# Rebalancing the low-part subtraction of the attention probabilities between VectorE and GpSimd, and moving the query low-part step on GpSimd

A Trainium2 kernel in raw Bass, reviewed for correctness before it was run.

## The reference

~~~python
import numpy as np
import jax
import jax.numpy as jnp
def _softmax(x, axis=-1):
    return jax.nn.softmax(x, axis=axis)
def _gelu(x):
    return jax.nn.gelu(x, approximate=True)
def _silu(x):
    return jax.nn.silu(x)
def _sigmoid(x):
    return jax.nn.sigmoid(x)
def _layernorm(x, axis=-1, eps=1e-05):
    m = jnp.mean(x, axis=axis, keepdims=True)
    v = jnp.var(x, axis=axis, keepdims=True)
    return (x - m) / jnp.sqrt(v + eps)
def _scatter_add(tgt, idx, src, axis=0):
    return tgt.at[idx].add(src)
def _segment_sum(src, seg, n):
    return jax.ops.segment_sum(src, seg, n)
kernel_name = 'mk_adaln_d1_jaxref_r8_e971c3'
def setup_inputs(seed: int=0):
    np.random.seed(seed)
    _w = jnp.asarray
    def _L0_attn_setup():
        import jax, jax.numpy as jnp
        import numpy as np
        B, S, HID = (1, 256, 256)
        H = 16
        Q_LORA, KV_LORA = (96, 64)
        D_NOPE, D_ROPE, D_V = (128, 64, 128)
        D_QK = D_NOPE + D_ROPE
        THETA = 10000.0
        EPS = 1e-06
        def _rms_norm(x, w, eps=EPS):
            var = jnp.mean(x * x, axis=-1, keepdims=True)
            return x * jax.lax.rsqrt(var + eps) * w
        def _rotate_half(x):
            x1 = x[..., ::2]
            x2 = x[..., 1::2]
            return jnp.stack((-x2, x1), axis=-1).reshape(x.shape)
        def _rope_cache(seq_len, dim, theta=THETA):
            inv_freq = 1.0 / theta ** (jnp.arange(0, dim, 2, dtype=jnp.float32) / dim)
            pos = jnp.arange(seq_len, dtype=jnp.float32)
            freqs = jnp.outer(pos, inv_freq)
            emb = jnp.concatenate((freqs, freqs), -1)
            return (jnp.cos(emb), jnp.sin(emb))
        def _apply_rope(x, cos, sin):
            cos = cos[None, None]
            sin = sin[None, None]
            return x * cos + _rotate_half(x) * sin
        key = jax.random.key(seed)
        ks = jax.random.split(key, 8)
        s = lambda fin: 1.0 / np.sqrt(fin)
        return {'x': jax.random.normal(ks[0], (B, S, HID), jnp.float32), 'w_qa': jax.random.normal(ks[1], (HID, Q_LORA), jnp.float32) * s(HID), 'q_a_norm_w': jnp.ones((Q_LORA,), jnp.float32), 'w_qb': jax.random.normal(ks[2], (Q_LORA, H * D_QK), jnp.float32) * s(Q_LORA), 'w_kva': jax.random.normal(ks[3], (HID, KV_LORA + D_ROPE), jnp.float32) * s(HID), 'kv_a_norm_w': jnp.ones((KV_LORA,), jnp.float32), 'w_kvb': jax.random.normal(ks[4], (KV_LORA, H * (D_NOPE + D_V)), jnp.float32) * s(KV_LORA), 'w_o': jax.random.normal(ks[5], (H * D_V, HID), jnp.float32) * s(H * D_V)}
    _L0_attn_in = _L0_attn_setup()
    def _L0_ffn_setup():
        import jax, jax.numpy as jnp
        import numpy as np
        B, S, D = (4, 256, 256)
        E, K, M = (8, 2, 128)
        key = jax.random.key(seed)
        k0, k1, k2, k3, k4 = jax.random.split(key, 5)
        d_scale = D ** (-0.5)
        m_scale = M ** (-0.5)
        return {'x': jax.random.normal(k0, (B, S, D), jnp.float32), 'w_gate': jax.random.normal(k1, (D, E), jnp.float32) * d_scale, 'wi_0': jax.random.normal(k2, (E, D, M), jnp.float32) * d_scale, 'wi_1': jax.random.normal(k3, (E, D, M), jnp.float32) * d_scale, 'wo': jax.random.normal(k4, (E, M, D), jnp.float32) * m_scale}
    _L0_ffn_in = _L0_ffn_setup()
    _L0_c = _w((lambda *s: np.random.randn(*s).astype(np.float32) * 0.05)(1, 256))
    _L0_wmod = _w((lambda *s: np.random.randn(*s).astype(np.float32) * 0.05)(256, 6 * 256) * 256 ** (-0.5))
    _d = {'L0_attn_x': _L0_attn_in['x'], 'L0_attn_w_qa': _L0_attn_in['w_qa'], 'L0_attn_q_a_norm_w': _L0_attn_in['q_a_norm_w'], 'L0_attn_w_qb': _L0_attn_in['w_qb'], 'L0_attn_w_kva': _L0_attn_in['w_kva'], 'L0_attn_kv_a_norm_w': _L0_attn_in['kv_a_norm_w'], 'L0_attn_w_kvb': _L0_attn_in['w_kvb'], 'L0_attn_w_o': _L0_attn_in['w_o'], 'L0_ffn_w_gate': _L0_ffn_in['w_gate'], 'L0_ffn_wi_0': _L0_ffn_in['wi_0'], 'L0_ffn_wi_1': _L0_ffn_in['wi_1'], 'L0_ffn_wo': _L0_ffn_in['wo'], 'L0_c': _L0_c, 'L0_wmod': _L0_wmod}
    _x0 = _d['L0_attn_x']
    _d['L0_attn_x'] = jax.random.normal(jax.random.fold_in(jax.random.key(seed), 1), (1, 2048, 256), dtype=_x0.dtype)
    del _x0
    return _d
def reference(L0_attn_x, L0_attn_w_qa, L0_attn_q_a_norm_w, L0_attn_w_qb, L0_attn_w_kva, L0_attn_kv_a_norm_w, L0_attn_w_kvb, L0_attn_w_o, L0_ffn_w_gate, L0_ffn_wi_0, L0_ffn_wi_1, L0_ffn_wo, L0_c, L0_wmod):
    def _L0_attn_ref(x, w_qa, q_a_norm_w, w_qb, w_kva, kv_a_norm_w, w_kvb, w_o):
        import jax, jax.numpy as jnp
        import numpy as np
        B, S, HID = (1, 256, 256)
        H = 16
        Q_LORA, KV_LORA = (96, 64)
        D_NOPE, D_ROPE, D_V = (128, 64, 128)
        D_QK = D_NOPE + D_ROPE
        THETA = 10000.0
        EPS = 1e-06
        def _rms_norm(x, w, eps=EPS):
            var = jnp.mean(x * x, axis=-1, keepdims=True)
            return x * jax.lax.rsqrt(var + eps) * w
        def _rotate_half(x):
            x1 = x[..., ::2]
            x2 = x[..., 1::2]
            return jnp.stack((-x2, x1), axis=-1).reshape(x.shape)
        def _rope_cache(seq_len, dim, theta=THETA):
            inv_freq = 1.0 / theta ** (jnp.arange(0, dim, 2, dtype=jnp.float32) / dim)
            pos = jnp.arange(seq_len, dtype=jnp.float32)
            freqs = jnp.outer(pos, inv_freq)
            emb = jnp.concatenate((freqs, freqs), -1)
            return (jnp.cos(emb), jnp.sin(emb))
        def _apply_rope(x, cos, sin):
            cos = cos[None, None]
            sin = sin[None, None]
            return x * cos + _rotate_half(x) * sin
        b, seq, _ = x.shape
        q = _rms_norm(x @ w_qa, q_a_norm_w) @ w_qb
        q = q.reshape(b, seq, H, D_QK).transpose(0, 2, 1, 3)
        q_nope, q_rope = (q[..., :D_NOPE], q[..., D_NOPE:])
        kv = x @ w_kva
        c_kv, k_rope = (kv[..., :KV_LORA], kv[..., KV_LORA:])
        kv_up = _rms_norm(c_kv, kv_a_norm_w) @ w_kvb
        kv_up = kv_up.reshape(b, seq, H, D_NOPE + D_V).transpose(0, 2, 1, 3)
        k_nope, v = (kv_up[..., :D_NOPE], kv_up[..., D_NOPE:])
        cos, sin = _rope_cache(seq, D_ROPE)
        q_rope = _apply_rope(q_rope, cos, sin)
        k_rope = _apply_rope(k_rope[:, None], cos, sin)
        k_rope = jnp.broadcast_to(k_rope, (b, H, seq, D_ROPE))
        q_full = jnp.concatenate((q_nope, q_rope), -1)
        k_full = jnp.concatenate((k_nope, k_rope), -1)
        scale = 1.0 / np.sqrt(D_QK)
        scores = jnp.einsum('bhsd,bhtd->bhst', q_full, k_full) * scale
        mask = jnp.tril(jnp.ones((seq, seq), bool))
        scores = jnp.where(mask[None, None], scores, jnp.finfo(scores.dtype).min)
        attn = jax.nn.softmax(scores, axis=-1)
        out = jnp.einsum('bhst,bhtd->bhsd', attn, v)
        out = out.transpose(0, 2, 1, 3).reshape(b, seq, H * D_V)
        return out @ w_o
    def _L0_ffn_ref(x, w_gate, wi_0, wi_1, wo):
        import jax, jax.numpy as jnp
        import numpy as np
        B, S, D = (4, 256, 256)
        E, K, M = (8, 2, 128)
        b, s, d = x.shape
        e = w_gate.shape[1]
        xf = x.reshape(-1, d)
        logits = jnp.dot(xf, w_gate)
        top_logits, top_idx = jax.lax.top_k(logits, K)
        weights = jax.nn.softmax(top_logits, axis=-1)
        flat_idx = top_idx.reshape(-1)
        sort_order = jnp.argsort(flat_idx)
        token_ids = sort_order // K
        sorted_x = jnp.take(xf, token_ids, axis=0)
        group_sizes = jnp.bincount(flat_idx, length=E).astype(jnp.int32)
        h0 = jax.lax.ragged_dot(sorted_x, wi_0, group_sizes)
        h1 = jax.lax.ragged_dot(sorted_x, wi_1, group_sizes)
        inter = jax.nn.silu(h0) * h1
        out_sorted = jax.lax.ragged_dot(inter, wo, group_sizes)
        unsort = jnp.argsort(sort_order)
        out = jnp.take(out_sorted, unsort, axis=0).reshape(-1, K, d)
        out = jnp.einsum('tkd,tk->td', out, weights)
        return out.reshape(b, s, d)
    x = L0_attn_x
    mod = (_silu(L0_c) @ L0_wmod).reshape(L0_c.shape[0], 6, 1, -1)
    sa, ca, ga, sb, cb, gb = (mod[:, 0], mod[:, 1], mod[:, 2], mod[:, 3], mod[:, 4], mod[:, 5])
    ga = (2 * (ga >= 0) - 1) * jnp.maximum(jnp.abs(ga), 0.25)
    gb = (2 * (gb >= 0) - 1) * jnp.maximum(jnp.abs(gb), 0.25)
    h = _layernorm(x, axis=-1) * (1 + ca) + sa
    x = x + ga * _L0_attn_ref(h, L0_attn_w_qa, L0_attn_q_a_norm_w, L0_attn_w_qb, L0_attn_w_kva, L0_attn_kv_a_norm_w, L0_attn_w_kvb, L0_attn_w_o)
    h = _layernorm(x, axis=-1) * (1 + cb) + sb
    x = x + gb * _L0_ffn_ref(h, L0_ffn_w_gate, L0_ffn_wi_0, L0_ffn_wi_1, L0_ffn_wo)
    return x
_drawn_inputs = setup_inputs
def setup_inputs(seed=0):
    import zlib
    import numpy as np
    out = dict(_drawn_inputs(seed))
    spreads = {'L0_attn_q_a_norm_w': (1.0, 0.6), 'L0_attn_kv_a_norm_w': (1.0, 0.6)}
    factors = {}
    for name, (base, spread) in spreads.items():
        noise = np.random.default_rng([zlib.crc32(name.encode()), seed]).standard_normal(out[name].shape)
        drawn = base * np.exp(spread * noise) if base else spread * noise
        out[name] = jnp.asarray(drawn.astype(out[name].dtype))
    for name, factor in factors.items():
        out[name] = (out[name] * factor).astype(out[name].dtype)
    return out
~~~

## The kernel before

This version passed the check below.

Parts that the change does not touch are left out, as marked.

~~~python
import math
from contextlib import ExitStack
import numpy as np
import concourse.bass as bass
import concourse.mybir as mybir
F32 = mybir.dt.float32
F32R = mybir.dt.float32r
BF16 = mybir.dt.bfloat16
F16 = mybir.dt.float16
U32 = mybir.dt.uint32
ACT = mybir.ActivationFunctionType
ALU = mybir.AluOpType
AXX = mybir.AxisListType.X
P = 128
S, D = 2048, 256
H, QL, KVL = 16, 96, 64
DN, DR, DV = 128, 64, 128
E, M = 8, 128
NT = S // P
NP = H // 2
KD = D // P
BT = 4
NB = NT // BT
BW = BT * P
SCALE = 1.0 / math.sqrt(DN + DR)
LN_EPS, RMS_EPS = 1e-5, 1e-6
MASKED = -1.0e30
P_SHIFT = 10 * math.log(2.0)
NG = NT // BT
ITEMS = [(g + NG * j, h) for g in range(NG) for j in ((0, 1, 2, 3) if g % 2 else (3, 2, 1, 0)) for h in range(2)]
NI = len(ITEMS)
CHUNKS = []
FIRST = []
for _k, (_i, _h) in enumerate(ITEMS):
    FIRST.append(len(CHUNKS))
    for _c in range(_i // 4 + 1):
        CHUNKS.append((_k, _c, min(4, _i + 1 - 4 * _c)))
NC = len(CHUNKS)
FIRST.append(NC)
S_RING, P_RING, PT_RING, MX_RING = 5, 8, 5, 8
assert NC % S_RING == NC % P_RING == NC % PT_RING == NI % MX_RING == 0
CREDIT = 32
ROUNDS = range(2, NI + 2)
PREP = {2 * BT * c + (3 if c % 2 else 2): c for c in range(NG)}
PART_ROUNDS = (0, 1, 2)
ADD_ROUND = 3
PREP_READS = ({"v": 1, "a": 1}, {"v": 1, "a": 1}, {"v": 1})
def chunks_of(item):
    ahead, k = divmod(item, NI)
    return [ahead * NC + s for s in range(FIRST[k], FIRST[k + 1])]
def evac_on_vector(s):
    return s % 4 == 3
def low_on_vector(s):
    return s % 4 == 1
def prep_parts(r):
    return [(c, part) for start, c in PREP.items() for part, after in enumerate(PART_ROUNDS) if start + after == r]
def prep_sums(r):
    return [c for start, c in PREP.items() if start + ADD_ROUND == r]
USES = []
for _r in ROUNDS:
    USES += [("t", s) for s in chunks_of(_r - 1)] + [("q", c, part) for c, part in prep_parts(_r)]
NU = len(USES)
assert NU % 2 == 0
USE = {u: n for n, u in enumerate(USES)}
def use_of(s):
    turn, at = divmod(s - FIRST[1], NC)
    return turn * NU + USE["t", FIRST[1] + at]
def readers(u):
    if u[0] == "q":
        return PREP_READS[u[2]]
    return {"v" if evac_on_vector(u[1]) else "a": 1}
def reads(e, n):
    return sum(readers(u).get(e, 0) for u in USES[:n])
READS = {e: reads(e, NU) for e in "av"}
FIRST_READS = {e: sum(r.get(e, 0) for r in PREP_READS) for e in "av"}
BASE_READS = {e: CREDIT + FIRST_READS[e] + READS[e] - reads(e, NU - FIRST[1]) for e in "av"}
BASE_USES = CREDIT + len(PREP_READS) + FIRST[1]
def lows(e, n):
    return sum(low_on_vector(s) == (e == "v") for s in range(n))
LOWS = {e: lows(e, NC) for e in "vp"}
MANY = [s for s in range(NC) if ITEMS[CHUNKS[s][0]][0] >= 4]
def adaln_block_kernel(nc, x, w_qa, q_norm, w_qb, w_kva, kv_norm, w_kvb, w_o, w_gate, wi_0, wi_1, wo, c, wmod,
                       cos_t, sin_t, cos_k, sin_k, out):
    stack = ExitStack()
    def sb(scope, name, shape, dt=F32):
        return scope.enter_context(nc.sbuf_tensor(name, shape, dt))
    def sem(name):
        return stack.enter_context(nc.semaphore(name))
    with stack:
        bank = [stack.enter_context(nc.psum_tensor(f"bank{n}", [P, BW], F32)) for n in range(8)]
        lat = sb(stack, "lat", [P, NT, H * KVL])
        w_vo = sb(stack, "w_vo", [P, NP, D])
        rowsum = sb(stack, "rowsum", [P, NT, H + 2, 4])
        ident = sb(stack, "ident", [P, P])
        gates = sb(stack, "gates", [P, 2, D])
        modc = sb(stack, "modc", [P, 4, KD])
        neg_half = sb(stack, "neg_half", [P, 2 * BT])
        turnstile = sb(stack, "turnstile", [P, 1])
        attn = ExitStack()
        kt_a_hi = sb(attn, "kt_a_hi", [P, S], F32R)
        kt_a_lo = sb(attn, "kt_a_lo", [P, S], F32R)
        kt_b_hi = sb(attn, "kt_b_hi", [P, S], F32R)
        kt_b_lo = sb(attn, "kt_b_lo", [P, S], F32R)
        ql_hi = sb(attn, "ql_hi", [QL, NG, BT, P], F32R)
        ql_lo = sb(attn, "ql_lo", [QL, NG, BT, P], F32R)
        values = sb(attn, "values", [P, NT, 2 * KVL], F16)
        cos2 = sb(attn, "cos2", [P, S])
        sin2 = sb(attn, "sin2", [P, S])
        ident16 = sb(attn, "ident16", [P, P], BF16)
        mask16 = sb(attn, "mask16", [P, P], BF16)
        wq_dram = nc.dram_tensor("wq_parts", (2, NP + 1, QL, 3 * P), F32, kind="Internal").ap()
        prepare(nc, sb, sem, locals())
        attend(nc, sb, sem, locals())
        attn.close()
        experts(nc, sb, sem, locals())
def prepare(nc, sb, sem, k):
    bank, lat, ident, modc, gates, neg_half = k["bank"], k["lat"], k["ident"], k["modc"], k["gates"], k["neg_half"]
    turnstile = k["turnstile"]
    w_vo, wq_dram, values, ident16, mask16 = k["w_vo"], k["wq_dram"], k["values"], k["ident16"], k["mask16"]
    kt = [(k["kt_a_hi"], k["kt_a_lo"]), (k["kt_b_hi"], k["kt_b_lo"]), (k["ql_hi"], k["ql_lo"])]
    with ExitStack() as own:
        flat = lat[:, :, :].rearrange("p t n -> p (t n)")
        ends = np.cumsum([0, H * (DN + DR), H * (DN + DV), H * D, KD * 6 * D, NT * DR, NT * DR]).tolist()
        wqb, wkvb, wov, wm, ck, sk = (flat[:, a:b] for a, b in zip(ends[:-1], ends[1:]))
        wqb = wqb[0:QL].rearrange("p (h n) -> p h n", h=H)
        wkvb = wkvb[0:KVL].rearrange("p (h n) -> p h n", h=H)
        wov = wov.rearrange("p (h n) -> p h n", h=H)
        wm = wm.rearrange("p (k n) -> p k n", k=KD)
        ck = ck.rearrange("p (t n) -> p t n", t=NT)
        sk = sk.rearrange("p (t n) -> p t n", t=NT)
        xs = sb(own, "xs", [P, NT, D])
        wa = sb(own, "wa", [P, KD, QL + KVL + DR])
        qnw = sb(own, "qnw", [QL, 1])
        kvnw = sb(own, "kvnw", [KVL, 1])
        wqb_t = sb(own, "wqb_t", [P, H, QL])
        wk_t = sb(own, "wk_t", [P, H, KVL])
        wv_t = sb(own, "wv_t", [P, H, KVL])
        wq_hi = sb(own, "wq_hi", [QL, NP, 3 * P], F32R)
        wq_lo = sb(own, "wq_lo", [QL, NP, 3 * P], F32R)
        ccol = sb(own, "ccol", [P, KD])
        csilu = sb(own, "csilu", [P, KD])
        crep = sb(own, "crep", [P, KD, P])
        stats = sb(own, "stats", [P, BT, 6])
        mv = sb(own, "mv", [P, BT, 2])
        rstd = sb(own, "rstd", [P, BT])
        junk = sb(own, "junk", [P, BT, QL + KVL])
        ms = sb(own, "ms", [P, BT, 2])
        rms = sb(own, "rms", [P, BT, 2])
        gate_place, xn_place, ht_place = (w[:, :, :].rearrange("p h n -> p (h n)") for w in (wv_t, wqb_t, wk_t))
        sign = gate_place[:, 0:2 * D].rearrange("p (a n) -> p a n", a=2)
        size = gate_place[:, 2 * D:4 * D].rearrange("p (a n) -> p a n", a=2)
        xn = xn_place[:, 0:BT * D].rearrange("p (t n) -> p t n", t=BT)
        qn = xn_place[:, BT * D:BT * (D + QL)].rearrange("p (t n) -> p t n", t=BT)
        ht = ht_place.rearrange("p (k n) -> p k n", k=KD)
        n_kk = BT * (2 * KVL + DR)
        kk = gate_place[:, 0:n_kk].rearrange("p (t n) -> p t n", t=BT)
        krot = gate_place[:, n_kk:n_kk + BT * DR].rearrange("p (t n) -> p t n", t=BT)
        ld_mod, ld_x, ld_qb, ld_kvb = sem("ld_mod"), sem("ld_x"), sem("ld_qb"), sem("ld_kvb")
        ld_o, ld_a, ld_rope, consts, wq_out = sem("ld_o"), sem("ld_a"), sem("ld_rope"), sem("consts"), sem("wq_out")
        silu_c, crep_ok, mod_mm, mod_ok, gate_ok = (sem(n) for n in ("silu_c", "crep_ok", "mod_mm", "mod_ok", "gate_ok"))
        gate_in, gate_parts, wscaled, wt_mm = sem("gate_in"), sem("gate_parts"), sem("wscaled"), sem("wt_mm")
        wt_a, wt_v, abs_mm, wqh_ok, wql_ok = sem("wt_a"), sem("wt_v"), sem("abs_mm"), sem("wqh_ok"), sem("wql_ok")
        vo_mm, vo_ok = sem("vo_mm"), sem("vo_ok")
        st_ok, mv_ok, var_ok, rstd_ok, xn_ok, xt_mm = (sem(n) for n in ("st_ok", "mv_ok", "var_ok", "rstd_ok", "xn_ok", "xt_mm"))
        ht_ok, a_mm, ms_ok, mse_ok, rms_ok, kk_v, kk_ok, kk_mm, hi_ok, lo_ok, vh_ok, vl_ok = (
            sem(n) for n in ("ht_ok", "a_mm", "ms_ok", "mse_ok", "rms_ok", "kk_v", "kk_ok", "kk_mm", "hi_ok", "lo_ok", "vh_ok", "vl_ok"))
        groups = [("q", g) for g in range(4)] + [("k", g) for g in range(2)] + [("v", g) for g in range(2)]
        def group_out(kind, g):
            if kind == "q":
                return wqb_t[:, 4 * g:4 * g + 4, :], bank[g][:, :].rearrange("p (h n) -> p h n", h=4)[:, :, 0:QL]
            n = 4 + g if kind == "k" else 6 + g
            to = wk_t if kind == "k" else wv_t
            return to[:, 8 * g:8 * g + 8, :], bank[n][:, :].rearrange("p (h n) -> p h n", h=8)
        even, odd = (wqb.rearrange("p (g two) n -> p g two n", two=2)[:, :, :, DN:].rearrange(
            "p g two (i e) -> p g two i e", e=2)[:, :, :, :, e] for e in range(2))
        def pair_cols(w, at, e):
            return w[:, :, at:at + DR].rearrange("p g (i e) -> p g i e", e=2)[:, :, :, e]
        moves = []
        for at, hd in ((KVL, 0), (P, 1)):
            moves += [(at, 0, even[:, :, hd], 1.0), (at, 1, odd[:, :, hd], 1.0)]
        for at, hd in ((2 * P, 1), (2 * P + DR, 0)):
            moves += [(at, 0, odd[:, :, hd], -1.0), (at, 1, even[:, :, hd], 1.0)]
        def block_of(w, n, b):
            return w[:, :, bass.ds(b, 1), :].rearrange("p g a n -> p g (a n)") if n == 2 else w[:, bass.ds(b * BW, BW)]
        def product_of(n):
            return bank[0][0:QL, :].rearrange("p (g n) -> p g n", n=P) if n == 2 else bank[6 + n][:, :]
        def abs_view(w, g, hd):
            at = 0 if hd == 0 else P + DR
            return w[:, 4 * g:4 * g + 4, at:at + KVL], bank[g][0:QL, :].rearrange(
                "p (j two n) -> p j two n", two=2, n=KVL)[:, :, hd, :]
        with nc.Block() as block:
            @block.sync
            def _(sp):
                for kd in range(KD):
                    sp.dma_start(ccol[:, kd:kd + 1], k["c"][0, kd * P:kd * P + P].rearrange("(p a) -> p a", a=1)).then_inc(ld_mod, 16)
                sp.dma_start(wm, k["wmod"].rearrange("(k p) n -> p k n", p=P)).then_inc(ld_mod, 16)
                sp.dma_start(qnw[:, :], k["q_norm"].rearrange("(p a) -> p a", a=1)).then_inc(ld_qb, 16)
                sp.dma_start(wqb, k["w_qb"].rearrange("p (h n) -> p h n", h=H)).then_inc(ld_qb, 16)
                sp.dma_start(wa[:, :, 0:QL], k["w_qa"].rearrange("(k p) n -> p k n", p=P)).then_inc(ld_a, 16)
                sp.dma_start(wa[:, :, QL:], k["w_kva"].rearrange("(k p) n -> p k n", p=P)).then_inc(ld_a, 16)
                sp.dma_start(wov, k["w_o"].rearrange("(h p) n -> p h n", p=P)).then_inc(ld_o, 16)
                sp.wait_ge(wqh_ok, 4 + len(moves))
                sp.wait_ge(wql_ok, 4 + len(moves))
                for part, w in enumerate((wq_hi, wq_lo)):
# ... lines 205 to 368 left out
                last.then_inc(mod_mm, 1)
                pe.wait_ge(crep_ok, KD)
                for j, part in enumerate((2, 5)):
                    for kk_ in range(KD):
                        last = pe.matmul(bank[1][:, j * D:j * D + D], crep[:, kk_, :], wm[:, kk_, part * D:part * D + D],
                                         start=(kk_ == 0), stop=(kk_ == KD - 1))
                last.then_inc(mod_mm, 1)
                pe.wait_ge(consts, 7)
                pe.wait_ge(wscaled, 2)
                pe.wait_ge(mod_ok, 1)
                pe.wait_ge(gate_ok, 1)
                for kind, g in groups:
                    n, step, rows, of = {"q": (g, 4, QL, wqb), "k": (4 + g, 8, KVL, wkvb), "v": (6 + g, 8, KVL, wkvb)}[kind]
                    at = DN if kind == "v" else 0
                    for j in range(step):
                        last = pe.transpose(bank[n][:, j * (BW // step):j * (BW // step) + rows],
                                            of[:, step * g + j, at:at + P], ident[0:rows, 0:rows])
                    last.then_inc(wt_mm, 1)
                pe.wait_ge(wt_a, 4)
                pe.wait_ge(wt_v, 4)
                for g in range(2):
                    for j in range(8):
                        last = pe.matmul(bank[g][0:QL, j * KVL:j * KVL + KVL], wqb_t[:, 8 * g + j, :], wk_t[:, 8 * g + j, :],
                                         start=True, stop=True)
                    last.then_inc(abs_mm, 1)
                pe.wait_ge(ld_o, 16)
                for n in range(NP // 2):
                    for j in range(4):
                        h = 4 * n + j
                        last = pe.matmul(bank[2 + n][(h % 2) * KVL:(h % 2) * KVL + KVL, (j // 2) * D:(j // 2) * D + D],
                                         wv_t[:, h, :], wov[:, h, :], start=True, stop=True)
                    last.then_inc(vo_mm, 1)
                pe.wait_ge(wql_ok, 4 + len(moves))
                pe.wait_ge(vo_ok, NP // 2)
                pe.wait_ge(ld_a, 32)
                with pe.Fori(0, NB) as b:
                    pe.wait_ge(xn_ok, b * BT + BT)
                    for kd in range(KD):
                        for t in range(BT):
                            last = pe.transpose(bank[kd][:, t * P:t * P + P], xn[:, t, kd * P:kd * P + P], ident[:, :])
                        last.then_inc(xt_mm, 1)
                    pe.wait_ge(ht_ok, b * KD + KD)
                    for t in range(BT):
                        for kd in range(KD):
                            last = pe.matmul(bank[2 + t][:, 0:QL + KVL + DR], ht[:, kd, t * P:t * P + P], wa[:, kd, :],
                                             start=(kd == 0), stop=(kd == KD - 1))
                        last.then_inc(a_mm, 1)
                    pe.wait_ge(kk_ok, b + 1)
                    for n, at in enumerate((0, KVL)):
                        for t in range(BT):
                            last = pe.transpose(bank[6 + n][:, t * P:t * P + P], kk[:, t, at:at + P], ident[:, :])
                        last.then_inc(kk_mm, 1)
                    for t in range(BT):
                        last = pe.transpose(bank[0][0:QL, t * P:t * P + P], qn[:, t, :], ident[:, :])
                    last.then_inc(kk_mm, 1)
def attend(nc, sb, sem, k):
    bank, lat, rowsum, ident, wq_dram, values = k["bank"], k["lat"], k["rowsum"], k["ident"], k["wq_dram"], k["values"]
    cos2, sin2, ident16, mask16 = k["cos2"], k["sin2"], k["ident16"], k["mask16"]
    kt_hi, kt_lo = (k["kt_a_hi"], k["kt_b_hi"]), (k["kt_a_lo"], k["kt_b_lo"])
    ql = (k["ql_hi"], k["ql_lo"])
    BEFORE = len(PREP_READS) + FIRST[1]
    s_bank, t_bank, o_bank = bank[0:S_RING], bank[S_RING:S_RING + 2], bank[S_RING + 2]
    with ExitStack() as own:
        wq = [sb(own, f"wq_pair_{p}", [QL, 3 * P], F32R) for p in ("hi", "lo")]
        q_hi = sb(own, "q_hi", [P, 2, 2, BW], F32R)
        q_lo = sb(own, "q_lo", [P, 2, 2, BW], F32R)
        qf = sb(own, "qf", [P, 2, BW])
        qs = sb(own, "qs", [P, BW])
        probs = sb(own, "probs", [P, P_RING, BW])
        pt = sb(own, "pt", [P, PT_RING, BW])
        pt_lo = sb(own, "pt_lo", [P, PT_RING, BW], F16)
        mx = sb(own, "mx", [P, MX_RING, 4])
        nmx = sb(own, "nmx", [P, MX_RING])
        shift = sb(own, "shift", [P, MX_RING])
        wq_in = sem("wq_in")
        q_sum = sem("q_sum")
        q_hi_ok = sem("q_hi_ok")
        q_lo_ok = sem("q_lo_ok")
        sc_done = sem("sc_done")
        chunk_max = sem("chunk_max")
        row_max = sem("row_max")
        max_ok = sem("max_ok")
        exp_done = sem("exp_done")
        use_done = sem("use_done")
        bank_read = {e: sem(f"bank_read_{e}") for e in "av"}
        low_ok = {e: sem(f"low_ok_{e}") for e in "vp"}
        pv_done = sem("pv_done")
        sum_read = sem("sum_read")
        zeroed = sem("zeroed")
        def count(n, turn, per_turn):
            return n if turn is None else turn * per_turn + n
        def wait_read(eng, hp, n):
            for e, steps in readers(USES[n % NU]).items():
                before = reads(e, n % NU) - (READS[e] if n < 0 else 0)
                eng.wait_ge(bank_read[e], count(BASE_READS[e] + before + steps, hp, READS[e]))
        def bank_of(use):
            return t_bank[use % 2]
        def query_products(pe, g, part, use):
            w = [wq[p][:, part * P:part * P + P] for p in range(2)]
            x = [ql[p][:, g].rearrange("p t n -> p (t n)") for p in range(2)]
            for n, (a, b) in enumerate(((0, 0), (0, 1), (1, 0))):
                last = pe.matmul(bank_of(use)[:, :], w[a], x[b], start=(n == 0), stop=(n == 2))
            last.then_inc(use_done, 1)
        ROT, PLAIN = (slice(DR, P), slice(0, DR)), (slice(0, DR), slice(DR, P))
        def query_cosine(dve, g, part, use):
            at = slice(g * BW, g * BW + BW)
            if part < 2:
                rot = ROT[part]
                dve.tensor_tensor(out=qf[rot, part, :], in0=bank_of(use)[rot, :], in1=cos2[rot, at],
                                  op=ALU.mult).then_inc(bank_read["v"], 1)
            else:
                dve.tensor_tensor(out=qs[:, :], in0=bank_of(use)[:, :], in1=sin2[:, at], op=ALU.mult).then_inc(bank_read["v"], 1)
        def query_plain(act, part, use):
            act.activation(qf[PLAIN[part], part, :], bank_of(use)[PLAIN[part], :], ACT.Copy).then_inc(bank_read["a"], 1)
        def query_sum(dve, hd):
            dve.tensor_tensor(out=qf[ROT[hd], hd, :], in0=qf[ROT[hd], hd, :], in1=qs[ROT[hd], :], op=ALU.add).then_inc(q_sum, 1)
        def query_high(act, g, hd, n):
            act.wait_ge(q_sum, n * 2 + (hd + 1))
            act.activation(q_hi[:, g % 2, hd, :], qf[:, hd, :], ACT.Copy).then_inc(q_hi_ok, 1)
        def query_low(pool, g, hd, n):
            pool.wait_ge(q_hi_ok, n * 2 + (hd + 1))
            pool.tensor_tensor(out=q_lo[:, g % 2, hd, :], in0=qf[:, hd, :], in1=q_hi[:, g % 2, hd, :].bitcast(F32),
                               op=ALU.subtract).then_inc(q_lo_ok, 1)
        with nc.Block() as block:
            @block.sync
            def _(sp):
                for part in range(2):
                    sp.dma_start(wq[part][:, :].bitcast(F32), wq_dram[part, 0]).then_inc(wq_in, 16)
                with sp.Fori(0, NP) as hp:
                    sp.wait_ge(use_done, hp * NU + (BASE_USES + USE["q", NG - 2, 2] + 1))
                    for part in range(2):
                        sp.dma_start(wq[part][:, :].bitcast(F32),
                                     wq_dram[part, bass.ds(hp + 1, 1)].rearrange("g p n -> (g p) n")).then_inc(wq_in, 16)
                sp.wait_ge(wq_in, 32 * (NP + 1))
            @block.gpsimd
            def _(pool):
                pool.memset(rowsum[:, :, :, :], 0.0).then_inc(zeroed, 1)
                for hd in range(2):
                    query_low(pool, 0, hd, 0)
                def low_parts(hp, s):
                    wait_read(pool, hp, use_of(s))
                    n = CHUNKS[s % NC][2] * P
                    full = pt[:, s % PT_RING, 0:n]
                    pool.tensor_tensor(out=pt_lo[:, s % PT_RING, 0:n], in0=full, in1=cut(full),
                                       op=ALU.subtract).then_inc(low_ok["p"], 1)
                for s in chunks_of(0):
                    if not low_on_vector(s):
                        low_parts(None, s)
                with pool.Fori(0, NP) as hp:
                    for r in ROUNDS:
                        for c in prep_sums(r - 1):
                            for hd in range(2):
                                query_low(pool, (c + 1) % NG, hd, hp * NG + (c + 1))
                        for s in chunks_of(r - 1):
                            if not low_on_vector(s):
                                low_parts(hp, s)
            @block.scalar
            def _(act):
                act.sem_inc(exp_done, CREDIT)
                act.sem_inc(bank_read["a"], CREDIT)
                act.wait_ge(zeroed, 1)
                for part in range(2):
                    act.wait_ge(use_done, CREDIT + part + 1)
                    query_plain(act, part, part - BEFORE)
                for hd in range(2):
                    query_high(act, 0, hd, 0)
                def exponentials(hp, s):
                    item, c, n = CHUNKS[s % NC]
                    i, h = ITEMS[item]
                    ahead = s // NC
                    act.wait_ge(max_ok, count(ahead * NI + item + 1, hp, NI))
                    if not (hp is None and s < P_RING):
                        act.wait_ge(use_done, count(BASE_USES + use_of(s - P_RING) + 1, hp, NU))
                    act.activation(probs[:, s % P_RING, 0:n * P], s_bank[s % S_RING][:, 0:n * P], ACT.Exp,
                                   bias=shift[:, item % MX_RING:item % MX_RING + 1],
                                   accum_out=rowsum[:, i, h, c:c + 1] if hp is None else
                                   rowsum[:, i, bass.ds(hp * 2 + (2 * ahead + h), 1), c]).then_inc(exp_done, 1)
                def evacuate(hp, s):
                    u, n = use_of(s), CHUNKS[s % NC][2]
                    act.wait_ge(use_done, count(BASE_USES + u + 1, hp, NU))
                    act.wait_ge(pv_done, count(CREDIT + s - PT_RING + 1, hp, NC))
                    act.activation(pt[:, s % PT_RING, 0:n * P], bank_of(u)[:, 0:n * P], ACT.Copy).then_inc(bank_read["a"], 1)
                def round_of(hp, r):
                    moves = [s for s in chunks_of(r - 1) if r >= 1 and not evac_on_vector(s)]
                    for s in moves[:2]:
                        evacuate(hp, s)
                    moves = moves[2:]
                    for s in chunks_of(r):
                        exponentials(hp, s)
                        if moves:
                            evacuate(hp, moves.pop(0))
                    for s in moves:
                        evacuate(hp, s)
                for r in range(2):
                    round_of(None, r)
                with act.Fori(0, NP) as hp:
                    for r in ROUNDS:
                        round_of(hp, r)
                        for c, part in prep_parts(r):
                            if part < 2:
                                use = USE["q", c, part]
                                act.wait_ge(use_done, hp * NU + (BASE_USES + use + 1))
                                act.wait_ge(q_lo_ok, hp * (2 * NG) + (2 * (c + 1)))
                                query_plain(act, part, use)
                        for c in prep_sums(r):
                            for hd in range(2):
                                query_high(act, (c + 1) % NG, hd, hp * NG + (c + 1))
            @block.vector
            def _(dve):
                dve.sem_inc(bank_read["v"], CREDIT)
                dve.sem_inc(sum_read, 1)
                for part in range(3):
                    dve.wait_ge(use_done, CREDIT + part + 1)
                    query_cosine(dve, 0, part, part - BEFORE)
                for e in "va":
                    dve.wait_ge(bank_read[e], CREDIT + FIRST_READS[e])
                for hd in range(2):
                    query_sum(dve, hd)
                def maximum(hp, item):
                    slot, chunks = item % MX_RING, chunks_of(item)
                    for s in chunks:
                        _, c, n = CHUNKS[s % NC]
                        of = s_bank[s % S_RING][:, 0:n * P]
                        dve.wait_ge(sc_done, count(s + 1, hp, NC))
                        if len(chunks) > 1:
                            dve.tensor_reduce(out=mx[:, slot, c:c + 1], in_=of, axis=AXX, op=ALU.max).then_inc(chunk_max, 1)
                        else:
                            dve.tensor_reduce(out=nmx[:, slot:slot + 1], in_=of, axis=AXX, op=ALU.max,
                                              negate=True).then_inc(row_max, 1)
                    if len(chunks) > 1:
                        ahead, s = divmod(chunks[-1], NC)
                        dve.wait_ge(chunk_max, count((ahead * len(MANY) + MANY.index(s) + 1), hp, len(MANY)))
                        dve.tensor_reduce(out=nmx[:, slot:slot + 1], in_=mx[:, slot, 0:len(chunks)], axis=AXX, op=ALU.max,
                                          negate=True).then_inc(row_max, 1)
                    dve.wait_ge(row_max, count(item + 1, hp, NI))
                    dve.tensor_scalar(shift[:, slot:slot + 1], nmx[:, slot:slot + 1], P_SHIFT, None, ALU.add).then_inc(max_ok, 1)
                def move(hp, item):
                    for s in chunks_of(item):
                        u, n = use_of(s), CHUNKS[s % NC][2]
                        full = pt[:, s % PT_RING, 0:n * P]
                        if evac_on_vector(s):
                            dve.wait_ge(use_done, count(BASE_USES + u + 1, hp, NU))
                            dve.wait_ge(pv_done, count(CREDIT + s - PT_RING + 1, hp, NC))
                            dve.tensor_copy(full, bank_of(u)[:, 0:n * P]).then_inc(bank_read["v"], 1)
                        if low_on_vector(s):
                            wait_read(dve, hp, u)
                            dve.tensor_tensor(out=pt_lo[:, s % PT_RING, 0:n * P], in0=full, in1=cut(full),
                                              op=ALU.subtract).then_inc(low_ok["v"], 1)
                for r in range(2):
                    maximum(None, r)
                    if r == 1:
                        move(None, 0)
                with dve.Fori(0, NP) as hp:
                    for r in ROUNDS:
                        maximum(hp, r)
                        for c in prep_sums(r):
                            for hd in range(2):
                                for part in (hd, 2):
                                    wait_read(dve, hp, USE["q", c, part])
                                query_sum(dve, hd)
                        move(hp, r - 1)
                        i, h = ITEMS[r - 2]
                        dve.wait_ge(pv_done, hp * NC + (CREDIT + FIRST[r - 1]))
                        dve.tensor_reduce(out=lat[:, i, bass.ds(hp * (2 * KVL) + h * KVL, KVL)],
                                          in_=o_bank[:, 0:2 * KVL].rearrange("p (a n) -> p n a", a=2), axis=AXX,
                                          op=ALU.add).then_inc(sum_read, 1)
                        for c, part in prep_parts(r):
                            use = USE["q", c, part]
                            dve.wait_ge(q_lo_ok, hp * (2 * NG) + (2 * (c + 1)))
                            dve.wait_ge(use_done, hp * NU + (BASE_USES + use + 1))
                            query_cosine(dve, (c + 1) % NG, part, use)
            @block.tensor
            def _(pe):
                pe.sem_inc(use_done, CREDIT)
                pe.sem_inc(pv_done, CREDIT)
                pe.wait_ge(wq_in, 32)
                for part in range(3):
                    if part == 2:
                        for e in "av":
                            pe.wait_ge(bank_read[e], CREDIT + PREP_READS[0][e])
                    query_products(pe, 0, part, part - BEFORE)
                for e in "av":
                    pe.wait_ge(bank_read[e], CREDIT + FIRST_READS[e])
                def scores(hp, item):
                    i, h = ITEMS[item % NI]
                    g, ahead = i % NG, item // NI
                    tok = (i // NG) * P
                    q = [w[:, g % 2, h, tok:tok + P] for w in (q_hi, q_lo)]
                    if item % (2 * BT) == 0:
                        pe.wait_ge(q_lo_ok, count(2 * (NG * ahead + g + 1), hp, 2 * NG))
                    for s in chunks_of(item):
                        _, c, n = CHUNKS[s % NC]
                        to = s_bank[s % S_RING]
                        cols = max(n * P, 2 * P)
                        at = slice(c * BW, c * BW + cols)
                        keys = [kt_hi[h][:, at], kt_lo[h][:, at]]
                        diagonal = s == chunks_of(item)[-1]
                        pe.wait_ge(exp_done, count(CREDIT + s - S_RING + 1, hp, NC))
                        for m, (a, b) in enumerate(((0, 0), (0, 1), (1, 0))):
                            last = pe.matmul(to[:, 0:cols], q[a], keys[b], start=(m == 0), stop=(m == 2 and not diagonal))
                        if diagonal:
                            last = pe.matmul(to[:, (n - 1) * P:n * P], ident16[:, :], mask16[:, :], start=False, stop=True)
                        last.then_inc(sc_done, 1)
                def transpose(hp, s):
                    u, n = use_of(s), CHUNKS[s % NC][2]
                    pe.wait_ge(exp_done, count(CREDIT + s + 1, hp, NC))
                    if not (hp is None and s < 2):
                        wait_read(pe, hp, u - 2)
# ... lines 677 to 679 left out
                def weigh(hp, s):
                    item, c, n = CHUNKS[s]
                    e = "v" if low_on_vector(s) else "p"
                    pe.wait_ge(low_ok[e], hp * LOWS[e] + lows(e, s + 1))
# ... lines 684 to 697 left out
                with pe.Fori(0, NP) as hp:
                    for r in ROUNDS:
# ... lines 700 to 707 left out
                        for c, part in prep_parts(r):
                            if c == NG - 1 and part == 0:
                                pe.wait_ge(wq_in, hp * 32 + 64)
                            use = USE["q", c, part]
                            wait_read(pe, hp, use - 2)
                            query_products(pe, (c + 1) % NG, part, use)
def cut(a):
    return a.bitcast(BF16).rearrange("p (n e) -> p n e", e=2)[:, :, 1]
def experts(nc, sb, sem, k):
    bank, lat, rowsum, ident, gates = k["bank"], k["lat"], k["rowsum"], k["ident"], k["gates"]
# ... lines 718 to 926 left out
NAMES = ["L0_attn_x", "L0_attn_w_qa", "L0_attn_q_a_norm_w", "L0_attn_w_qb", "L0_attn_w_kva", "L0_attn_kv_a_norm_w",
         "L0_attn_w_kvb", "L0_attn_w_o", "L0_ffn_w_gate", "L0_ffn_wi_0", "L0_ffn_wi_1", "L0_ffn_wo", "L0_c", "L0_wmod"]
def rotary_tables():
    inv = (np.float32(1.0) / np.float32(10000.0) ** (np.arange(0, DR, 2, dtype=np.float32) / np.float32(DR))).astype(np.float32)
    freqs = np.outer(np.arange(S, dtype=np.float32), inv).astype(np.float32)
    emb = np.concatenate((freqs, freqs), -1)
    return np.cos(emb).astype(np.float32), np.sin(emb).astype(np.float32)
def kernel(**inputs):
    import concourse.bacc as bacc
# ... lines 936 to 938 left out
    signs = np.where(np.arange(DR) % 2 == 0, np.float32(-1), np.float32(1))
    grouped = [np.ascontiguousarray(t.reshape(BT, NG, P, DR).transpose(3, 1, 0, 2).reshape(DR, S)) for t in (cos, sin)]
    tables = {"rope_cos_by_feature": grouped[0], "rope_sin_by_feature": grouped[1],
              "rope_cos_by_token": cos, "rope_sin_by_token": sin * signs}
    arrays = {f"in_{n}": np.ascontiguousarray(inputs[n]) for n in NAMES} | tables
    args = [nc.dram_tensor(n, a.shape, mybir.dt.from_np(a.dtype), kind="ExternalInput").ap() for n, a in arrays.items()]
    out = nc.dram_tensor("out_0", (1, S, D), F32, kind="ExternalOutput").ap()
    adaln_block_kernel(nc, *args, out)
    result = run_bass_kernel_spmd(nc, [arrays], core_ids=[0])
    return result.results[0]["out_0"]
~~~

## The change

The attention loop splits each transposed probability chunk into a high part and an fp16 remainder `pt_lo`, and shares the subtraction between the Vector and Pool engines. This version gives Vector a larger share: every third chunk, plus all chunks of the short items with `i < 4`, so that Pool falls behind less. On Pool, the query low parts are issued at the end of the round that forms their sums, after that round's chunk remainders. The wait counts follow from `low_on_vector` through `lows` and `LOWS`.

~~~diff
--- before.py
+++ after.py
@@ -50,9 +50,9 @@
     return [ahead * NC + s for s in range(FIRST[k], FIRST[k + 1])]
 def evac_on_vector(s):
     return s % 4 == 3
 def low_on_vector(s):
-    return s % 4 == 1
+    return s % 3 == 1 or ITEMS[CHUNKS[s % NC][0]][0] < 4
 def prep_parts(r):
     return [(c, part) for start, c in PREP.items() for part, after in enumerate(PART_ROUNDS) if start + after == r]
 def prep_sums(r):
     return [c for start, c in PREP.items() if start + ADD_ROUND == r]
@@ -515,14 +515,14 @@
                     if not low_on_vector(s):
                         low_parts(None, s)
                 with pool.Fori(0, NP) as hp:
                     for r in ROUNDS:
-                        for c in prep_sums(r - 1):
-                            for hd in range(2):
-                                query_low(pool, (c + 1) % NG, hd, hp * NG + (c + 1))
                         for s in chunks_of(r - 1):
                             if not low_on_vector(s):
                                 low_parts(hp, s)
+                        for c in prep_sums(r):
+                            for hd in range(2):
+                                query_low(pool, (c + 1) % NG, hd, hp * NG + (c + 1))
             @block.scalar
             def _(act):
                 act.sem_inc(exp_done, CREDIT)
                 act.sem_inc(bank_read["a"], CREDIT)
~~~

## The check

The check is the build for the chip, then a run in the instruction-level simulator with its race detector on. The run must end, and the outputs must be finite and agree with the reference within bounds. The ways it can end:

A. it passes
B. a data race: two accesses to the same memory (SBUF, PSUM or DRAM) that nothing orders, a PSUM bank conflict among them
C. a semaphore race: a wait that different increments can meet, or an increment or clear that is not ordered with a wait and can change what the wait sees
D. deadlock or hang: instructions wait on each other for ever, whether the build finds the cycle, the simulator stops, or the run times out
E. NaN or inf turns up in an output or on the way
F. wrong values: finite, but they differ from the reference by more than the check allows
G. a read of memory that was never written or still holds another tile's data, or an access out of bounds
H. the build refuses the kernel: no space, an operand or instruction that the hardware rules do not allow, or a check of the builder such as low-precision accumulation
I. the chip stops the program with an error

## The review, before the run

**Sizes.** NG = 4, NI = 32 and NC = 80. Items of group 0 have 4,4,3,3,2,2,1,1 chunks, so FIRST begins 0, 4, 8, 11, 14, 16, 18, 19. The loop runs NP = 8 trips over rounds 2..33.

**Pool order.** Before, `prep_sums(r - 1)` ran at the head of round r. Now `prep_sums(r)` runs at the tail of round r. Sums fall in rounds 5, 14, 21 and 30, so nothing crosses the loop edge and the Pool instruction sequence is the same. `query_low` still waits on `q_hi_ok`. Safe.

**Chunks that Vector both evacuates and subtracts.** The old classes `s % 4 == 3` and `s % 4 == 1` were disjoint; now s = 7 is in both. `wait_read(dve, hp, u)` sits between the copy and the subtraction, so the same-engine read after write is ordered. Safe.

**Bank reads.** `readers` depends on `evac_on_vector`, which uses `s % 4`. Since 80 % 4 = 0 it is unchanged and periodic. Safe.

**Deadlock.** Vector's extra subtractions wait on evacuations by ScalarE. These wait for `pv_done` of chunk s-5, whose remainder comes earlier in chunk order. The old split already had this kind of dependency, for example at the single-chunk item s = 21. No cycle found.

**Totals of `low_ok`.** Over chunks 0..79, `s % 3 == 1` gives 27. The `i < 4` clause adds 18, 20, 21, 59 and 60. So LOWS is v = 32 and p = 48. The producers do chunks 0..3 before the loop and 4..83 in each trip. Chunks 0..3 hold one v (1); chunks 80..83 hold one v (82). Each trip therefore adds exactly 32 and 48, with no drift and no starved wait.

**Which engine does which chunk: least trust.** `chunks_of(32)` returns 80..83, the next trip's chunks 0..3, and the producers call `low_on_vector` on those raw numbers. The new rule indexes `CHUNKS[s % NC]` in its second clause but uses bare `s % 3` in its first. Since 80 % 3 = 2, the rule is not periodic in NC.

- The consumer `weigh` uses `CHUNKS[s]`, so its s is 0..3. It takes chunk 1 as Vector's and 0, 2, 3 as Pool's.
- The producers in round 33 assign 82 (chunk 2) to Vector and 80, 81, 83 (chunks 0, 1, 3) to Pool.

Trip 0 is consistent, because the prologue uses 0..3. From hp = 1, `weigh(hp, 0)` waits for p >= 48·hp + 1, which is chunk 80. That is correct.

`weigh(hp, 1)` waits for v >= 32·hp + 1, which Vector's chunk 82 meets. The remainder it consumes is chunk 81's, in `pt_lo` slot 81 % 5 = 1, written by Pool as increment 48·hp + 2. TensorE waits for that value only at `weigh(hp, 2)`, one chunk late.

**Any other order?** Only TensorE waits on `low_ok`. Pool's other loop signal, `q_lo_ok`, last rises in round 30, before chunk 81. Vector's subtraction of 82 waits only on `bank_read`. So nothing orders Pool's write of `pt_lo` slot 1 before the matmul that reads it.

The early `pv_done` from that weigh also lets the evacuation of the chunk five later overwrite `pt` slot 1 while Pool may still be reading it. Equal totals hide all this from a counting check, and the race detector sees unordered accesses.

**Other kinds.** `low_ok["v"]` and `low_ok["p"]` each have one incrementing engine, in order, so there is no semaphore ambiguity. Slot 1 has old finite contents, so NaN is unlikely. Stale remainders would only perturb low-order bits. Shapes and dtypes are unchanged, so the build has nothing new to refuse.

Chances: A 6, B 86, C 2, D 2, E 0, F 3, G 1, H 0, I 0.

Forecast: B

## The result

The version failed with a data race.

~~~text
RaceCondition: Single-core race (core 0)
READ(pt_lo) without proper synchronization with prior op WRITE(pt_lo) which is Pool instruction #97, but this READ is only synchronized with Pool instructions through #96.
Prior Instruction I-963 :  PL TensorTensor wait:S[bank_read_a]>=R[Pool_tmp_960] out=[dt.float16@pt_lo_set+512:[[2560, 128], [1, 512]]] in=[dt.float32@pt_set+512:[[2560, 128], [1, 512]], dt.bfloat16@pt_set+1025:[[5120, 128], [2, 512]]] op=AluOpType.subtract  update:S[low_ok_p]++1
Current Instruction I-3781 :  PE Matmult out=[dt.float32@bank7_set:[[512, 128], [1, 64]]] in=[dt.float16@values_set+512:[[2048, 128], [1, 64]], dt.float16@pt_lo_set+512:[[2560, 128], [1, 128]]] start_tensor_calc=False stop_tensor_calc=False tile_size=(128, 128) tile_position=(0, 0) 
~~~

## The repair

A later version passed the same check. Against the failing version:

~~~diff
--- before.py
+++ after.py
@@ -43,21 +43,21 @@
 ROUNDS = range(2, NI + 2)
 PREP = {2 * BT * c + (3 if c % 2 else 2): c for c in range(NG)}
 PART_ROUNDS = (0, 1, 2)
 ADD_ROUND = 3
 PREP_READS = ({"v": 1, "a": 1}, {"v": 1, "a": 1}, {"v": 1})
 def chunks_of(item):
     ahead, k = divmod(item, NI)
     return [ahead * NC + s for s in range(FIRST[k], FIRST[k + 1])]
 def evac_on_vector(s):
-    return s % 4 == 3
+    return CHUNKS[s % NC][1] == 3
 def low_on_vector(s):
-    return s % 3 == 1 or ITEMS[CHUNKS[s % NC][0]][0] < 4
+    return CHUNKS[s % NC][1] == 0
 def prep_parts(r):
     return [(c, part) for start, c in PREP.items() for part, after in enumerate(PART_ROUNDS) if start + after == r]
 def prep_sums(r):
     return [c for start, c in PREP.items() if start + ADD_ROUND == r]
 USES = []
 for _r in ROUNDS:
     USES += [("t", s) for s in chunks_of(_r - 1)] + [("q", c, part) for c, part in prep_parts(_r)]
 NU = len(USES)
 assert NU % 2 == 0
~~~

## Why

**The fault.** It lies in the new rule:

`return s % 3 == 1 or ITEMS[CHUNKS[s % NC][0]][0] < 4`

The second clause reduces `s` modulo NC; the first does not. NC is 80 and 80 % 3 = 2, so chunk s and chunk s + 80 can get different engines. The old `s % 4 == 1` was safe because 80 % 4 = 0.

Both numberings are in use. In the last round of a trip, r = 33, `chunks_of(r - 1)` is `chunks_of(32)` = 80..83. These are the next trip's chunks 0..3, made one trip ahead. The producers test `low_on_vector` on 80..83. The consumer `weigh` reads `CHUNKS[s]` without a modulus, so it uses 0..3. These chunks belong to ITEMS[0], which has i = 12, so only the first clause decides:

- Producers: 82 % 3 = 1, so Vector writes 82, and Pool writes 80, 81 and 83.
- `weigh`: 1 % 3 = 1, so it takes chunk 1 as Vector's and 0, 2 and 3 as Pool's.

The totals agree, at 32 for Vector and 48 for Pool per trip, so the counts do not drift from trip to trip. From the second trip on:

1. `weigh(hp, 0)` waits for `low_ok["p"]` at 48·hp + 1, which is chunk 80.
2. `weigh(hp, 1)` waits for `low_ok["v"]` at 32·hp + 1, which is chunk 82.
3. It then reads slot 81 % 5 = 1. Pool wrote that slot as increment 48·hp + 2, which TensorE has not yet waited for.

Chunk 2 escapes, because the wait in step 2 already covers 82. Chunk 83 is Pool's on both sides.

**The message.** Both operands sit at `pt_lo_set+512`, slot 1 with BW = 512. The writer is a Pool subtraction 512 wide, waiting on `bank_read_a`; 81 % 4 = 1 gives that evacuation to ScalarE. Its threshold is a register, `R[Pool_tmp_960]`, as in the loop body. The reader also takes `values_set+512`, which is token tile 4, the first of chunk c = 1. Among Pool's chunks in the loop, 41 and 81 match slot, width and c. Producer and consumer agree on 41. The text "is Pool instruction #97, but this READ is only synchronized with Pool instructions through #96" fits chunk 80 waited for and chunk 81, the next Pool instruction, not.

**The repair.** The line that cures it is

`return CHUNKS[s % NC][1] == 0`

It depends on `s` only through `s % NC`, so 81 and 1 get the same engine. Chunk 80 is now Vector's, and 81, 82 and 83 are Pool's. `weigh(hp, 1)` then waits for 48·hp + 1, which is chunk 81 itself. The totals are again 32 and 48, so the cure is the assignment and not the counts. It orders the accesses; it does not merely silence the check.

The change to `evac_on_vector` is not needed for this fault, since `s % 4` already repeated every 80 chunks. It keeps Vector's evacuations (c = 3) apart from its subtractions (c = 0). In the failing change, moving `query_low` on Pool left the instruction sequence the same and plays no part.

**Not settled.** Reducing `s` modulo NC in the first clause alone should also remove the fault (not run). The run stopped at the race, so it does not show how far the outputs would have been off. Parts of `weigh` and the start of its loop are left out, so its reads are inferred from the visible lines and the operands in the message. Pool instructions in the left-out lines also keep #97 from being counted out to a trip.

## On a chip

Yes, it could do harm: the engines run independently and only semaphores order them, as the Trainium skill's "Trainium Architecture — The Big Picture" states, and in the code no wait covers Pool's write of chunk 81 before TensorE reads it. If Pool is late, the matmul uses remainders left in slot 1 by an earlier chunk, or a mix of old and new, and nothing in the printed code would notice. Whether timing would usually hide this, and how large the output error would be, is not shown.

## The review in hindsight

The review was right in the letter and in the place. The step that decided it was to evaluate the rule under both numberings: "The new rule indexes `CHUNKS[s % NC]` in its second clause but uses bare `s % 3` in its first. Since 80 % 3 = 2, the rule is not periodic in NC."

It had just shown that the totals per trip are 32 and 48 on both sides, and it did not stop there. It listed chunks 80..83 against 0..3 engine by engine and found the one exposed chunk, in `pt_lo` slot 1, written by Pool and read one wait too early. The tool's operands at `pt_lo_set+512` and the gap between #96 and #97 agree with that.

It also looked for another order: `q_lo_ok`, Pool's other signal in the loop, last rises in round 30 of the trip, before chunk 81. The move of `query_low` was correctly shown to leave Pool's order as it was.

Its further claim, that an early `pv_done` could let `pt` slot 1 be overwritten while Pool reads it, fits the visible waits, but rests on TensorE's order of transposes and weighs, which is in the left-out lines. The run stopped at `pt_lo` and shows nothing about it.

## What to carry to other kernels

When a predicate assigns work to engines by a running index, and one side uses the raw index while the other uses it reduced modulo the loop's period, check that the predicate repeats with that period. Here 80 % 4 = 0 hid the difference and 80 % 3 = 2 exposed it. Matching totals per trip show that the counts do not drift, not that each wait stands for the right item; list the items carried across the loop edge and check that each wait names the engine that really makes that item. Writing the rule in terms of the reduced index, as the repair does for `low_on_vector`, makes the two numberings agree; the waits themselves still have to be checked.
